# A change to a kernel

A Trainium2 kernel in raw Bass for eight cores. Each change is traced through the code before it is run; then its result is given, and at the end why.

## The inputs

From the reference program:

~~~python
kernel_name = 'mk_seq_postln_d1_jaxref_1024_752de4'
def setup_inputs(seed: int = 0):
    np.random.seed(seed)
    _w = jnp.asarray
    def _L0_attn_setup():
        import jax, jax.numpy as jnp
        import numpy as np
        D_MODEL = 1024
        B, S = (4, 4096)
        def _linear_scan(x_scan, a):
            def combine(l, r):
                al, xl = l
                ar, xr = r
                return (al * ar, ar * xl + xr)
            _, h = jax.lax.associative_scan(combine, (a, x_scan), axis=1)
            return h
        key = jax.random.key(seed)
        ks = jax.random.split(key, 4)
        scale = 1.0 / np.sqrt(D_MODEL)
        return {'x': jax.random.normal(ks[0], (B, S, D_MODEL), dtype=jnp.float32), 'Wg': jax.random.normal(ks[1], (D_MODEL, D_MODEL), dtype=jnp.float32) * scale, 'bg': jnp.zeros((D_MODEL,), dtype=jnp.float32), 'Wv': jax.random.normal(ks[2], (D_MODEL, D_MODEL), dtype=jnp.float32) * scale, 'bv': jnp.zeros((D_MODEL,), dtype=jnp.float32), 'Wd': jax.random.normal(ks[3], (D_MODEL, D_MODEL), dtype=jnp.float32) * scale, 'bd': jnp.ones((D_MODEL,), dtype=jnp.float32)}
    _L0_attn_in = _L0_attn_setup()
    def _L0_ffn_setup():
        import jax, jax.numpy as jnp
        import numpy as np
        DIM = 1024
        def _reference_tuple_inner(x, W_r, W_k, W_v, mu_r, mu_k):
            B, T, C = x.shape
            x_prev = jnp.concatenate([jnp.zeros((B, 1, C), x.dtype), x[:, :-1, :]], axis=1)
            xr = mu_r * x + (1.0 - mu_r) * x_prev
            xk = mu_k * x + (1.0 - mu_k) * x_prev
            r = jax.nn.sigmoid(jnp.einsum('btc,dc->btd', xr, W_r))
            k = jnp.einsum('btc,dc->btd', xk, W_k)
            k_act = jnp.square(jax.nn.relu(k))
            out = r * jnp.einsum('btc,dc->btd', k_act, W_v)
            new_state = x[:, -1, :]
            return (out, new_state)
        key = jax.random.key(seed)
        ks = jax.random.split(key, 6)
        B, T, C = (8, 2048, DIM)
        x = jax.random.normal(ks[0], (B, T, C), dtype=jnp.float32)
        s = 1.0 / np.sqrt(C)
        W_r = jax.random.uniform(ks[1], (C, C), jnp.float32, -s, s)
        W_k = jax.random.uniform(ks[2], (C, C), jnp.float32, -s, s)
        W_v = jax.random.uniform(ks[3], (C, C), jnp.float32, -s, s)
        mu_r = jax.random.uniform(ks[4], (C,), jnp.float32)
        mu_k = jax.random.uniform(ks[5], (C,), jnp.float32)
        return {'x': x, 'W_r': W_r, 'W_k': W_k, 'W_v': W_v, 'mu_r': mu_r, 'mu_k': mu_k}
    _L0_ffn_in = _L0_ffn_setup()
    _d = {
        "L0_attn_x": _L0_attn_in["x"],
        "L0_attn_Wg": _L0_attn_in["Wg"],
        "L0_attn_bg": _L0_attn_in["bg"],
        "L0_attn_Wv": _L0_attn_in["Wv"],
        "L0_attn_bv": _L0_attn_in["bv"],
        "L0_attn_Wd": _L0_attn_in["Wd"],
        "L0_attn_bd": _L0_attn_in["bd"],
        "L0_ffn_W_r": _L0_ffn_in["W_r"],
        "L0_ffn_W_k": _L0_ffn_in["W_k"],
        "L0_ffn_W_v": _L0_ffn_in["W_v"],
        "L0_ffn_mu_r": _L0_ffn_in["mu_r"],
        "L0_ffn_mu_k": _L0_ffn_in["mu_k"],
    }
    _x0 = _d["L0_attn_x"]
    _d["L0_attn_x"] = jax.random.normal(jax.random.fold_in(jax.random.key(seed), 1), (8, 4096, 1024), dtype=_x0.dtype)
    del _x0
    return _d
~~~

## The kernel

This version passes the check below. Parts that the changes do not touch are left out, as marked.

~~~python
import contextlib
import numpy as np
import concourse.bass as bass
import concourse.mybir as mybir
from concourse.bass_utils import run_bass_kernel_spmd
F32 = mybir.dt.float32
BF16 = mybir.dt.bfloat16
AF = mybir.ActivationFunctionType
ALU = mybir.AluOpType
D = 1024
NB = 8
T = 8
N = 512
SEQ = T * N
EPS = 1e-5
LAST = T - 1
H = N // 2
UNITS = [(t, k) for t in range(T) for k in range(NB)]
UIDX = {tk: u for u, tk in enumerate(UNITS)}
NU = len(UNITS)
NSLOT = NU + NB * T
END = NSLOT
STAT_AT = {t: 8 * t + 11 for t in range(T)}
STAT_AT.update({T + t: NU + 8 * t + (11 if t < T - 2 else 10) for t in range(T - 1)})
Q_STATS = {s: q for q, s in STAT_AT.items()}
Q_FIRST = {s + 1: q for q, s in STAT_AT.items()}
Q_SECOND = {s + 2: q for q, s in STAT_AT.items()}
Q_THIRD = {s + 3: q for q, s in STAT_AT.items()}
Q_FOURTH = {s + 4: q for q, s in STAT_AT.items()}
SUM_AT = {}
SQ_AT = {}
ADD1_AT = {}
ADD2_AT = {}
ADD3_AT = {}
for t in range(T):
    at = STAT_AT[t]
    free = STAT_AT[t - 1] + 1 if t else 0
    squares = (at - 8, at - 6, at - 3, at - 3)
    for k in range(4):
        SUM_AT.setdefault(max(free, UIDX[(t, 4 + k)] + 1), []).append((t, k))
        SQ_AT.setdefault(squares[k], []).append((t, k))
        if t < LAST:
            SUM_AT.setdefault(NU + 8 * t + 8, []).append((T + t, k))
            SQ_AT.setdefault(NU + 8 * t + (7, 8, 9, 9)[k], []).append((T + t, k))
    ADD1_AT[at - 3] = t
    ADD2_AT[at - 2] = t
    ADD3_AT[at - 1] = t
    if t < LAST:
        ADD1_AT[NU + 8 * t + 8] = T + t
        ADD2_AT[STAT_AT[T + t] - 1] = T + t
        ADD3_AT[STAT_AT[T + t] - 1] = T + t
MIX_AT = {}
for t in range(1, T):
    for k in range(NB):
        at = (2, 2, 3, 3, 4, 4, 5, 5) if t == 1 else (1, 2, 2, 3, 3, 4, 5, 5)
        MIX_AT.setdefault(NU + 8 * (t - 1) + at[k], []).append((t, k))
W_AT = {20 + 3 * i: (i // 4, i % 4) for i in range(12)}
ZUSE = {t: (t % 2, t // 2 + 1) for t in range(T)}
def build_nc():
    nc = bass.Bass("TRN2", target_bir_lowering=False)
    xt = nc.dram_tensor("xt", [T, 2, 128, 4 * N], F32, kind="ExternalInput").ap()
    wg_d = nc.dram_tensor("wg", [NB, 128, 1024], F32, kind="ExternalInput").ap()
    wv_d = nc.dram_tensor("wv", [NB, 128, 1024], F32, kind="ExternalInput").ap()
    wd_d = nc.dram_tensor("wd", [NB, 128, 1024], F32, kind="ExternalInput").ap()
    wr_d = nc.dram_tensor("wr", [NB, 128, 1024], F32, kind="ExternalInput").ap()
    wk_d = nc.dram_tensor("wk", [NB, 128, 1024], F32, kind="ExternalInput").ap()
    wo_d = nc.dram_tensor("wvf", [NB, 128, 1024], F32, kind="ExternalInput").ap()
    bpk_d = nc.dram_tensor("bpk", [128, 40], F32, kind="ExternalInput").ap()
    yt = nc.dram_tensor("yt", [T, 128, NB * N], F32, kind="ExternalOutput").ap()
    y1d = nc.dram_tensor("y1d", [128, NB * SEQ], F32, kind="Internal").ap()
    y1d3 = y1d.rearrange("p (k n) -> p k n", k=NB)
    es = contextlib.ExitStack()
    with es:
        def sb(name, shape, dt, stack=es):
            return stack.enter_context(nc.sbuf_tensor(name, shape, dt))
        wrb = sb("wrb", [128, 8192], BF16)
        wkb = sb("wkb", [128, 8192], BF16)
        wob = sb("wob", [128, 8192], BF16)
        z0 = sb("z0", [128, NB * (N + 1)], F32)
        z1 = sb("z1", [128, NB * (N + 1)], F32)
        xbf = [sb("xbf0", [128, NB * N], BF16), sb("xbf1", [128, NB * N], BF16)]
        xra = sb("xra", [128, NB * N], BF16)
        y1a = sb("y1a", [128, NB * (N + 1)], F32)
        muy = sb("muy", [128, 2 * N], F32)
        omu = sb("omu", [128, 16], F32)
        zs = sb("zs", [128, 4 * N], BF16)
# ... lines 87 to 90 left out
        bpk = sb("bpk_s", [128, 40], F32)
        ones = sb("ones", [128, 128], BF16)
# ... lines 93 to 95 left out
        wgb = sb("wgb", [128, 8192], BF16, part_a)
        wvb = sb("wvb", [128, 8192], BF16, part_a)
        wdb = sb("wdb", [128, 8192], BF16, part_a)
        xres = sb("xres", [128, 4 * N], F32, part_a)
        sg = sb("sg", [128, 2 * N], F32, part_a)
# ... lines 101 to 107 left out
        bank = [es.enter_context(nc.psum_tensor(f"b{i}", [128, N], F32)) for i in range(6)]
        psm = es.enter_context(nc.psum_tensor("psm", [128, N], F32))
        psq = es.enter_context(nc.psum_tensor("psq", [128, N], F32))
        def sem(name):
            return es.enter_context(nc.semaphore(name))
        s_const, s_bpk = sem("const"), sem("bpk_in")
        s_wa = [[sem(f"w{g}{k}_in") for g in "gvd"] for k in range(NB)]
        s_xf = [sem(f"xf{k}_in") for k in range(NB)]
        s_xc = sem("x0_cast")
        s_wr, s_wk, s_wo = sem("wr_in"), sem("wk_in"), sem("wo_in")
        s_xbf = [sem(f"xbf{i}_in") for i in range(3)]
        s_xres = [sem(f"xres{i}_in") for i in range(4)]
        s_st = [[sem(f"z{i}_out{h}") for h in range(2)] for i in range(2)]
        s_y1 = [sem(f"y1_{k}_in") for k in range(NB)]
        s_yo = [[sem(f"y{i}_out{h}") for h in range(2)] for i in range(2)]
        s_trio, s_grp, s_stat = sem("trio"), sem("grp"), sem("stat")
        s_sg, s_tv, s_sd = sem("sg_done"), sem("tv_done"), sem("sd_done")
        s_msq, s_rs, s_zq = sem("msq"), sem("rs"), sem("zq_done")
        s_rl, s_kab, s_r = sem("rl_done"), sem("kab_done"), sem("r_done")
        s_xs, s_scan, s_var, s_sub, s_app = sem("xs"), sem("scan"), sem("var_done"), sem("sub"), sem("app")
        s_myk, s_myr, s_xk, s_xr, s_om = sem("muy_k"), sem("muy_r"), sem("xk_mix"), sem("xr_mix"), sem("om")
        s_aff, s_car, s_z, s_zs, s_res = sem("aff"), sem("car"), sem("z_add"), sem("zs_done"), sem("res_add")
        s_rend, s_zsv, s_end_st, s_end_sq = sem("res_end"), sem("zs_end"), sem("end_stat"), sem("end_msq")
        s_end_var, s_end_ln, s_end_rs = sem("end_var"), sem("end_ln"), sem("end_rs")
        s_end_sub, s_end_app, s_end_out = sem("end_sub"), sem("end_app"), sem("end_out")
        s_omu, s_zero = sem("omu"), sem("y1_zero")
        s_add1, s_add2, s_add3, s_zqs = sem("sq_add1"), sem("sq_add2"), sem("sq_add3"), sem("zqs_done")
        block = es.enter_context(nc.Block())
        zqb = zq[:, :].bitcast(BF16)
        xf = y1a[:, 0:NB * N]
        y1buf = [y1a, z0]
        xk = [xra, xbf[1]]
        xr = [xbf[0], xrb]
        xin = [xbf[0], xbf[1], xra]
        def blk(t, k):
            return t[:, k * N:(k + 1) * N]
        def ring(t, i, n):
            return t[:, (i % n) * N:(i % n + 1) * N]
        def zcols(q, lo, hi):
            if q >= T:
                return rb[(q - T) % 2][:, lo * N:hi * N]
            return (z0, z1)[ZUSE[q][0]][:, lo * N:hi * N]
        def z3(q, h):
            return zcols(q, 4 * h, 4 * h + 4).rearrange("p (k n) -> p k n", k=4)
        def y1now(t, k):
            return y1buf[t % 2][:, k * (N + 1) + 1:(k + 1) * (N + 1)]
        def half1(k, h):
            first = k * (N + 1) + 1 + h * H
            return y1buf[LAST % 2][:, first:first + H]
        def y1prev(t, k):
            return y1buf[t % 2][:, k * (N + 1):k * (N + 1) + N]
        rend = rb[LAST % 2]
        endv = var
        pm = (psm, bank[(24 * LAST + 32) % 6])
        pq = (psq, bank[(24 * LAST + 33) % 6])
        def cols(h):
            return slice(h * H, (h + 1) * H)
        def half(t, k, h):
            return t[:, k * N + h * H:k * N + (h + 1) * H]
        def halves(t, k, n, h):
            return t[:, k * N:(k + n) * N].rearrange("p (k n) -> p k n", k=n)[:, :, h * H:(h + 1) * H]
        def over4(t):
            return bass.AP(t, 0, [[N, 128], [0, 4], [1, H]])
        mean4 = bass.AP(psm, 0, [[N, 128], [0, 4], [1, N]])
        rstd4 = bass.AP(psq, 0, [[N, 128], [0, 4], [1, N]])
        def wt(w, k, kc):
            return w[:, (k * 8 + kc) * 128:(k * 8 + kc + 1) * 128]
        @block.sync
        def _(sp):
            for k in range(NB):
                sp.dma_start(out=blk(xf, k), in_=xt[0, k // 4][:, (k % 4) * N:(k % 4 + 1) * N]).then_inc(s_xf[k], 16)
            sp.dma_start(out=bpk[:, :], in_=bpk_d).then_inc(s_bpk, 16)
            def load_res(u):
                t, k = UNITS[u]
                sp.wait_ge(s_z, u - 3 if u >= 12 else u - 7)
                sp.dma_start(out=ring(xres, u, 4), in_=xt[t, k // 4][:, (k % 4) * N:(k % 4 + 1) * N]).then_inc(s_xres[u % 4], 16)
            def load_y1(t, k):
                b, n = ZUSE[t]
                sp.wait_ge(s_st[b][k // 4], 16 * n)
                if t == 0:
                    sp.wait_ge(s_zero, 1)
                    sp.dma_start(out=y1now(0, k), in_=y1d3[:, k, 0:N]).then_inc(s_y1[k], 16)
                    return
                b, n = ZUSE[t - 1]
                sp.wait_ge(s_st[b][k // 4], 16 * n)
                if t == 1:
                    sp.wait_ge(s_st[0][0], 16 * ZUSE[6][1])
                    sp.wait_ge(s_st[0][1], 16 * ZUSE[6][1])
                else:
                    sp.wait_ge(s_res, 8 * (t - 2) + k + 1)
                sp.dma_start(out=y1buf[t % 2][:, k * (N + 1):(k + 1) * (N + 1)],
                             in_=y1d3[:, k, t * N - 1:(t + 1) * N]).then_inc(s_y1[k], 16)
            def store(q, h):
                sp.wait_ge(s_app, 2 * q + h + 1)
                if q < T:
                    sp.dma_start(out=y1d3[:, 4 * h:4 * h + 4, q * N:(q + 1) * N],
                                 in_=z3(q, h)).then_inc(s_st[ZUSE[q][0]][h], 16)
                else:
                    sp.dma_start(out=yt[q - T][:, 4 * h * N:(4 * h + 4) * N],
                                 in_=zcols(q, 4 * h, 4 * h + 4)).then_inc(s_yo[(q - T) % 2][h], 16)
            for s in range(END):
                if 8 <= s + 3 < NU:
                    load_res(s + 3)
                if s in Q_THIRD:
                    store(Q_THIRD[s], 0)
                if s in Q_FOURTH:
                    store(Q_FOURTH[s], 1)
                if s == 44:
                    for k in range(NB):
                        load_y1(0, k)
                if s == NU - 1:
                    for k in range(NB):
                        load_y1(1, k)
                if s >= NU + 7:
                    t, j = (s - NU - 7) // 8 + 2, (s - NU - 7) % 8
                    if t < T and j < 3:
                        for k in ((0, 1), (2, 3, 4), (5, 6, 7))[j]:
                            load_y1(t, k)
            yl = yt[LAST].rearrange("p (k n) -> p k n", k=NB)
            for h in range(2):
                for j in range(2):
                    sp.wait_ge(s_end_app, 2 * h + j + 1)
                    sp.dma_start(out=yl[:, 4 * j:4 * j + 4, cols(h)],
                                 in_=halves(rend, 4 * j, 4, h)).then_inc(s_end_out, 16)
            for i in range(2):
                for h in range(2):
                    sp.wait_ge(s_yo[i][h], 16 * (T // 2 - i))
            sp.wait_ge(s_end_out, 64)
        @block.gpsimd
        def _(g):
            def load_x(t, h):
                if t >= 3:
                    last = UIDX[(t - 3, NB - 1)]
                    g.wait_ge(s_trio, 3 * last + 3)
                g.dma_start(out=xin[t % 3][:, 4 * h * N:(4 * h + 4) * N], in_=xt[t, h]).then_inc(s_xbf[t % 3], 16)
            def load_wa(k):
                cols = slice(k * 1024, (k + 1) * 1024)
                g.dma_start(out=wgb[:, cols], in_=wg_d[k]).then_inc(s_wa[k][0], 16)
                g.dma_start(out=wvb[:, cols], in_=wv_d[k]).then_inc(s_wa[k][1], 16)
                g.dma_start(out=wdb[:, cols], in_=wd_d[k]).then_inc(s_wa[k][2], 16)
            load_wa(0)
            g.wait_ge(s_xf[4], 16)
            for k in range(1, 4):
                load_wa(k)
            def affine(u):
                g.wait_ge(s_sd, u + 1)
                g.tensor_scalar(out=ring(aa, u, 2), in0=ring(aa, u, 2), scalar1=0.998, scalar2=0.001,
                                op0=ALU.mult, op1=ALU.add).then_inc(s_aff, 1)
            def z_add(u):
                t, k = UNITS[u]
                g.wait_ge(s_scan, u + 1)
                zb = zcols(t, k, k + 1)
                g.tensor_copy(out=carry[:, k:k + 1], in_=zb[:, N - 1:N]).then_inc(s_car, 1)
                g.wait_ge(s_car, u + 1)
                if t == 0:
                    residual = blk(xf, k)
                else:
                    g.wait_ge(s_xres[u % 4], 16 * (u // 4 - 1))
                    residual = ring(xres, u, 4)
                g.tensor_tensor(out=zb, in0=zb, in1=residual, op=ALU.add).then_inc(s_z, 1)
            def pair_sum(q, k):
                if q < T:
                    g.wait_ge(s_z, UIDX[(q, 4 + k)] + 1)
                else:
                    g.wait_ge(s_res, 8 * (q - T) + 4 + k + 1)
                if q >= 1:
                    g.wait_ge(s_stat, q)
                g.tensor_tensor(out=blk(zs, k), in0=zcols(q, k, k + 1), in1=zcols(q, 4 + k, 5 + k),
                                op=ALU.add).then_inc(s_zs, 1)
            def res_add(t, k):
                g.wait_ge(s_om, 8 * t + k + 1)
                zb = blk(rb[t % 2], k)
                g.tensor_tensor(out=zb, in0=zb, in1=y1now(t, k), op=ALU.add).then_inc(s_res, 1)
            for s in range(END):
# ... lines 282 to 285 left out
                if NU < s <= NSLOT:
                    t, j = (s - 1 - NU) // 8, (s - 1 - NU) % 8
                    for i in range(3 * j, 3 * j + 3):
                        if i >= 16 and t < LAST:
                            res_add(t, i - 16)
                for q, k in SUM_AT.get(s, ()):
                    pair_sum(q, k)
                if s in (0, 1, 3, 4):
                    load_wa({0: 4, 1: 5, 3: 6, 4: 7}[s])
                if s in (2, 6, 9, 17, 25, 33, 41):
                    t = {2: 1, 6: 2, 9: 3, 17: 4, 25: 5, 33: 6, 41: 7}[s]
                    load_x(t, 0)
                    load_x(t, 1)
                if s == 12:
                    g.wait_ge(s_z, 8)
                    g.memset(bass.AP(y1a, 0, [[NB * (N + 1), 128], [N + 1, NB]]), 0.0).then_inc(s_zero, 1)
                if s in W_AT:
                    of, c = W_AT[s]
                    cols_c = slice(c * 2048, (c + 1) * 2048)
                    if of == 0:
                        g.dma_start(out=wrb[:, cols_c].rearrange("p (k n) -> p k n", k=2), in_=wr_d[2 * c:2 * c + 2].rearrange("k p n -> p k n")).then_inc(s_wr, 16)
                    elif of == 1:
                        g.dma_start(out=wob[:, cols_c].rearrange("p (k n) -> p k n", k=2), in_=wo_d[2 * c:2 * c + 2].rearrange("k p n -> p k n")).then_inc(s_wo, 16)
                    else:
                        g.dma_start(out=wkb[:, cols_c].rearrange("p (k n) -> p k n", k=2), in_=wk_d[2 * c:2 * c + 2].rearrange("k p n -> p k n")).then_inc(s_wk, 16)
            def res_half(j):
                h, k = j // 8, j % 8
                g.wait_ge(s_om, 8 * LAST + j + 1)
                zb = half(rend, k, h)
                g.tensor_tensor(out=zb, in0=zb, in1=half1(k, h), op=ALU.add).then_inc(s_res, 1)
            def pair_half(h, k):
                g.wait_ge(s_res, 8 * LAST + 8 * h + 4 + k + 1)
                g.tensor_tensor(out=half(zs, k, h), in0=half(rend, k, h), in1=half(rend, 4 + k, h),
                                op=ALU.add).then_inc(s_zs, 1)
            for h in range(2):
                for k in range(NB - h):
                    res_half(8 * h + k)
                    if h == 1 and 4 <= k < 6:
                        pair_half(h, k - 4)
        @block.scalar
        def _(a):
            a.wait_ge(s_bpk, 16)
            a.wait_ge(s_const, 4)
            def evac(u):
                t, k = UNITS[u]
                b = 3 * (u % 2)
                if u >= 2:
                    a.wait_ge(s_scan, u - 1)
                a.wait_ge(s_trio, 3 * u + 1)
                a.activation(out=ring(sg, u, 2), in_=bank[b][:, :], func=AF.Sigmoid,
                             bias=bpk[:, k:k + 1]).then_inc(s_sg, 1)
                a.wait_ge(s_trio, 3 * u + 2)
                a.activation(out=bank[b + 1][:, :], in_=bank[b + 1][:, :], func=AF.Tanh,
                             bias=bpk[:, 8 + k:9 + k]).then_inc(s_tv, 1)
                a.wait_ge(s_trio, 3 * u + 3)
                a.activation(out=ring(aa, u, 2), in_=bank[b + 2][:, :], func=AF.Sigmoid,
                             bias=bpk[:, 16 + k:17 + k]).then_inc(s_sd, 1)
            def square(q, p):
                if q < T:
                    a.wait_ge(s_z, UIDX[(q, 2 * p + 1)] + 1)
                else:
                    a.wait_ge(s_res, 8 * (q - T) + 2 * p + 2)
                if p >= 2:
                    a.wait_ge(s_add1, q + 1)
                elif q >= 1:
                    a.wait_ge(s_zqs, q)
                a.activation(out=zq[:, (p % 2) * 2 * N:(p % 2 + 1) * 2 * N], in_=zcols(q, 2 * p, 2 * p + 2),
                             func=AF.Square).then_inc(s_zq, 1)
            def square_mean(q):
                a.wait_ge(s_stat, q + 1)
                a.activation(out=var[:, :], in_=psm[:, :], func=AF.Square).then_inc(s_msq, 1)
            def rstd(q):
                a.wait_ge(s_var, q + 1)
                a.activation(out=var[:, :], in_=var[:, :], func=AF.Ln, bias=eps[:, 0:1]).then_inc(s_msq, 1)
                a.wait_ge(s_msq, 2 * q + 2)
                a.activation(out=psq[:, :], in_=var[:, :], func=AF.Exp, scale=-0.5).then_inc(s_rs, 1)
            def relu(n):
                t, k = n // 8, n % 8
                gidx = 24 * t + k
                a.wait_ge(s_grp, gidx + 1)
                if n >= 2:
                    a.wait_ge(s_kab, n - 1)
                else:
                    a.wait_ge(s_scan, NU)
                a.activation(out=ring(rl, n, 2), in_=bank[gidx % 6][:, :], func=AF.Relu).then_inc(s_rl, 1)
            def relu_square(n):
                t, k = n // 8, n % 8
                a.wait_ge(s_rl, n + 1)
                if t >= 2:
                    a.wait_ge(s_grp, 24 * (t - 2) + 24)
                a.activation(out=blk(kab[t % 2], k), in_=ring(rl, n, 2), func=AF.Square).then_inc(s_kab, 1)
            def gate(n):
                t, k = n // 8, n % 8
                gidx = 24 * t + 8 + k
                a.wait_ge(s_grp, gidx + 1)
                if t >= 2:
                    a.wait_ge(s_yo[t % 2][k // 4], 16 * (t // 2))
                a.activation(out=blk(rb[t % 2], k), in_=bank[gidx % 6][:, :], func=AF.Sigmoid).then_inc(s_r, 1)
            def muy_k(t, k):
                a.wait_ge(s_y1[k], 16 * (t + 1))
                if t == 1 and k < 2:
                    a.wait_ge(s_xr, 8)
                elif 8 * t + k >= 2:
                    a.wait_ge(s_xk, 8 * t + k - 1)
                a.activation(out=ring(muy, k, 2), in_=y1now(t, k), func=AF.Copy,
                             scale=bpk[:, 32 + k:33 + k]).then_inc(s_myk, 1)
            def muy_r(t, k):
                a.wait_ge(s_y1[k], 16 * (t + 1))
                if t == 0 and k < 2:
                    a.wait_ge(s_xk, 8)
                elif t == 1 and k < 2:
                    a.wait_ge(s_scan, NU)
                else:
                    a.wait_ge(s_xr, 8 * t + k - 1)
                a.activation(out=ring(muy2 if t else muy, k, 2), in_=y1now(t, k), func=AF.Copy,
                             scale=bpk[:, 24 + k:25 + k]).then_inc(s_myr, 1)
            for s in range(END):
                if s in Q_FIRST:
# ... lines 404 to 428 left out
            def square_half(h, k, n, added, count):
                a.wait_ge(added, count)
                if h == 0 and k == 0:
                    a.wait_ge(s_stat, 2 * T - 1)
                a.activation(out=halves(zqb, k, n, h), in_=halves(rend, k, n, h), func=AF.Square).then_inc(s_zq, 1)
            def statistics(h):
                a.wait_ge(s_end_st, h + 1)
                a.activation(out=endv[:, cols(h)], in_=pm[h][:, 0:H], func=AF.Square).then_inc(s_end_sq, 1)
                a.wait_ge(s_end_var, h + 1)
                a.activation(out=endv[:, cols(h)], in_=endv[:, cols(h)], func=AF.Ln,
                             bias=eps[:, 0:1]).then_inc(s_end_ln, 1)
                a.wait_ge(s_end_ln, h + 1)
                a.activation(out=pq[h][:, 0:H], in_=endv[:, cols(h)], func=AF.Exp,
                             scale=-0.5).then_inc(s_end_rs, 1)
# ... lines 443 to 450 left out
        @block.vector
        def _(v):
            v.memset(ones[:, :], 1.0 / D).then_inc(s_const, 1)
            v.memset(zs[:, 0:N], 0.0).then_inc(s_const, 1)
            v.memset(carry[:, :], 0.0).then_inc(s_const, 1)
            v.memset(eps[:, :], EPS).then_inc(s_const, 1)
            for k in range(NB):
                v.wait_ge(s_xf[k], 16)
                v.tensor_copy(out=blk(xbf[0], k), in_=blk(xf, k)).then_inc(s_xc, 1)
            v.wait_ge(s_bpk, 16)
            v.wait_ge(s_const, 4)
            v.tensor_scalar(out=omu[:, :], in0=bpk[:, 24:40], scalar1=-1.0, scalar2=1.0,
                            op0=ALU.mult, op1=ALU.add).then_inc(s_omu, 1)
            v.wait_ge(s_omu, 1)
            def product(u):
                b = 3 * (u % 2)
                v.wait_ge(s_sg, u + 1)
                v.wait_ge(s_tv, u + 1)
                v.tensor_tensor(out=ring(sg, u, 2), in0=ring(sg, u, 2), in1=bank[b + 1][:, :],
                                op=ALU.mult).then_inc(s_xs, 1)
            def scan(u):
                t, k = UNITS[u]
                v.wait_ge(s_aff, u + 1)
                v.wait_ge(s_xs, u + 1)
                if t >= 1:
                    v.wait_ge(s_car, UIDX[(t - 1, k)] + 1)
                b, n = ZUSE[t]
                if n >= 2:
                    v.wait_ge(s_st[b][k // 4], 16 * (n - 1))
                v.tensor_tensor_scan(out=zcols(t, k, k + 1), data0=ring(aa, u, 2), data1=ring(sg, u, 2),
                                     initial=carry[:, k:k + 1], op0=ALU.mult, op1=ALU.add).then_inc(s_scan, 1)
            def variance(q):
                v.wait_ge(s_msq, 2 * q + 1)
                v.tensor_tensor(out=var[:, :], in0=psq[:, :], in1=var[:, :],
                                op=ALU.subtract).then_inc(s_var, 1)
            def centre(q, h):
                v.wait_ge(s_zs, 4 * q + 4)
                v.wait_ge(s_zq, 4 * q + 4)
                v.tensor_tensor(out=z3(q, h), in0=z3(q, h), in1=mean4, op=ALU.subtract).then_inc(s_sub, 1)
            def scale(q, h):
                v.wait_ge(s_rs, q + 1)
                v.wait_ge(s_sub, 2 * q + h + 1)
                v.tensor_tensor(out=z3(q, h), in0=z3(q, h), in1=rstd4, op=ALU.mult).then_inc(s_app, 1)
            def add_first(q):
                v.wait_ge(s_zq, 4 * q + 2)
                v.tensor_tensor(out=acc[:, :], in0=zq[:, 0:2 * N], in1=zq[:, 2 * N:4 * N],
                                op=ALU.add).then_inc(s_add1, 1)
            def add_second(q):
                v.wait_ge(s_zq, 4 * q + 4)
                v.tensor_tensor(out=zq[:, 0:2 * N], in0=zq[:, 0:2 * N], in1=zq[:, 2 * N:4 * N],
                                op=ALU.add).then_inc(s_add2, 1)
            def add_third(q):
                v.wait_ge(s_add2, q + 1)
                v.tensor_tensor(out=acc[:, :], in0=acc[:, :], in1=zq[:, 0:2 * N], op=ALU.add).then_inc(s_add3, 1)
                v.wait_ge(s_add3, q + 1)
                if q >= 1:
                    v.wait_ge(s_stat, q)
                v.tensor_tensor(out=zqs[:, :], in0=acc[:, 0:N], in1=acc[:, N:2 * N],
                                op=ALU.add).then_inc(s_zqs, 1)
            def mix_k(t, k):
                v.wait_ge(s_myk, 8 * t + k + 1)
                if t == 0:
                    v.wait_ge(s_zero, 1)
                if t < 2:
                    v.wait_ge(s_trio, 3 * UIDX[((5, 7)[t], NB - 1)] + 3)
                else:
                    v.wait_ge(s_grp, 24 * (t - 2) + 8)
                v.scalar_tensor_tensor(out=blk(xk[t % 2], k), in0=y1prev(t, k), scalar=omu[:, 8 + k:9 + k],
                                       in1=ring(muy, k, 2), op0=ALU.mult, op1=ALU.add).then_inc(s_xk, 1)
            def mix_r(t, k):
                v.wait_ge(s_myr, 8 * t + k + 1)
                if t == 0:
                    v.wait_ge(s_trio, 3 * UIDX[(6, NB - 1)] + 3)
                elif t == 1:
                    v.wait_ge(s_z, NU)
                else:
                    v.wait_ge(s_grp, 24 * (t - 2) + 16)
                v.scalar_tensor_tensor(out=blk(xr[t % 2], k), in0=y1prev(t, k), scalar=omu[:, k:k + 1],
                                       in1=ring(muy2 if t else muy, k, 2), op0=ALU.mult,
                                       op1=ALU.add).then_inc(s_xr, 1)
            def gated(t, k):
                gidx = 24 * t + 16 + k
                v.wait_ge(s_r, 8 * t + k + 1)
                v.wait_ge(s_grp, gidx + 1)
                zb = blk(rb[t % 2], k)
                v.tensor_tensor(out=zb, in0=zb, in1=bank[gidx % 6][:, :], op=ALU.mult).then_inc(s_om, 1)
            for s in range(END):
                if s in ADD1_AT and s < NU + 8:
                    add_first(ADD1_AT[s])
                if s in ADD2_AT and s < NU + 8:
                    add_second(ADD2_AT[s])
                if s in ADD3_AT and s < NU + 8:
                    add_third(ADD3_AT[s])
                if s in Q_FIRST:
                    variance(Q_FIRST[s])
                if s < NU:
                    product(s)
                    scan(s)
                elif s < NSLOT:
                    t, j = (s - NU) // 8, (s - NU) % 8
                    for i in range(3 * j, 3 * j + 3):
                        if i >= 16 and t < LAST:
                            gated(t, i - 16)
                if s in Q_FIRST:
# ... lines 555 to 574 left out
            def gated_half(j):
                h, k = j // 8, j % 8
                v.wait_ge(s_r, 8 * LAST + k + 1)
                v.wait_ge(s_grp, 24 * LAST + 16 + j + 1)
                zb = half(rend, k, h)
                v.tensor_tensor(out=zb, in0=zb, in1=bank[(24 * LAST + 16 + j) % 6][:, 0:H],
                                op=ALU.mult).then_inc(s_om, 1)
            def variance_half(h):
                v.wait_ge(s_end_sq, h + 1)
                v.tensor_tensor(out=endv[:, cols(h)], in0=pq[h][:, 0:H], in1=endv[:, cols(h)],
                                op=ALU.subtract).then_inc(s_end_var, 1)
            def centre_half(h, j):
                zb = halves(rend, 4 * j, 4, h)
                v.tensor_tensor(out=zb, in0=zb, in1=over4(pm[h]), op=ALU.subtract).then_inc(s_end_sub, 1)
            def scale_half(h, j):
                v.wait_ge(s_end_rs, h + 1)
                v.wait_ge(s_end_sub, 2 * h + j + 1)
                zb = halves(rend, 4 * j, 4, h)
                v.tensor_tensor(out=zb, in0=zb, in1=over4(pq[h]), op=ALU.mult).then_inc(s_end_app, 1)
            def pair_first(k):
                v.wait_ge(s_res, 8 * LAST + 4 + k + 1)
                if k == 0:
                    v.wait_ge(s_stat, 2 * T - 1)
                v.tensor_tensor(out=half(zs, k, 0), in0=half(rend, k, 0), in1=half(rend, 4 + k, 0),
                                op=ALU.add).then_inc(s_zsv, 1)
# ... lines 600 to 617 left out
            v.wait_ge(s_res, 8 * LAST + 15)
            v.tensor_tensor(out=half(zs, 2, 1), in0=half(rend, 2, 1), in1=half(rend, 6, 1),
                            op=ALU.add).then_inc(s_zsv, 1)
            v.wait_ge(s_rend, 1)
            v.tensor_tensor(out=half(zs, 3, 1), in0=half(rend, 3, 1), in1=half(rend, 7, 1),
                            op=ALU.add).then_inc(s_zsv, 1)
            scale_half(0, 1)
            variance_half(1)
            centre_half(1, 0)
            centre_half(1, 1)
            scale_half(1, 0)
            scale_half(1, 1)
        @block.tensor
        def _(p):
            p.wait_ge(s_const, 4)
            for _ in range(36):
                p.matmul(out=psm[:, :], lhsT=ones[:, :], rhs=zs[:, 0:N], start=True, stop=True)
            def trio(u):
                t, k = UNITS[u]
                b = 3 * (u % 2)
                if u == 0:
                    for kc in range(NB):
                        p.wait_ge(s_xc, kc + 1)
                        for gi, w in enumerate((wgb, wvb, wdb)):
                            if kc == 0:
                                p.wait_ge(s_wa[0][gi], 16)
                            mm = p.matmul(out=bank[gi][:, :], lhsT=wt(w, 0, kc), rhs=blk(xin[0], kc),
                                          start=(kc == 0), stop=(kc == NB - 1))
                            if kc == NB - 1:
                                mm.then_inc(s_trio, 1)
                    return
                if t >= 1 and k == 0:
                    p.wait_ge(s_xbf[t % 3], 32 * (t // 3 + (t % 3 != 0)))
                for gi, (w, freed) in enumerate(((wgb, s_sg), (wvb, s_xs), (wdb, s_sd))):
                    if t == 0:
                        p.wait_ge(s_wa[k][gi], 16)
                    if u >= 2:
                        p.wait_ge(freed, u - 1)
                    for kc in range(NB):
                        mm = p.matmul(out=bank[b + gi][:, :], lhsT=wt(w, k, kc), rhs=blk(xin[t % 3], kc),
                                      start=(kc == 0), stop=(kc == NB - 1))
                    mm.then_inc(s_trio, 1)
            def group(t, i):
                gidx = 24 * t + i
                kind, k = i // 8, i % 8
                old = gidx - 6
                if old < 0:
                    u = NU - 2 + gidx // 3
                    p.wait_ge((s_sg, s_xs, s_sd)[gidx % 3], u + 1)
                else:
                    p.wait_ge((s_rl, s_r, s_om)[old % 24 // 8], 8 * (old // 24) + old % 8 + 1)
                w = (wkb, wrb, wob)[kind]
# ... lines 670 to 672 left out
                for kc in range(NB):
                    if kind == 0 and k == 0:
                        p.wait_ge(s_xk, 8 * t + kc + 1)
                    if kind == 1 and k == 0:
                        p.wait_ge(s_xr, 8 * t + kc + 1)
                    if kind == 2 and k == 0:
                        p.wait_ge(s_kab, 8 * t + kc + 1)
                    mm = p.matmul(out=bank[gidx % 6][:, :], lhsT=wt(w, k, kc), rhs=blk(rhs, kc),
                                  start=(kc == 0), stop=(kc == NB - 1))
                mm.then_inc(s_grp, 1)
            def stats(q):
                if q >= 1:
                    p.wait_ge(s_app, 2 * q)
                for k in range(4):
                    p.wait_ge(s_zs, 4 * q + k + 1)
                    p.matmul(out=psm[:, :], lhsT=ones[:, :], rhs=blk(zs, k), start=(k == 0), stop=(k == 3))
                p.wait_ge(s_zqs, q + 1)
                p.matmul(out=psq[:, :], lhsT=ones[:, :], rhs=zqs[:, :], start=True, stop=True).then_inc(s_stat, 1)
            for s in range(END):
                if s < NU:
# ... lines 693 to 700 left out
            def out_half(j):
# ... lines 702 to 707 left out
                for kc in range(NB):
                    if j == 0:
                        p.wait_ge(s_kab, 8 * LAST + kc + 1)
                    mm = p.matmul(out=bank[gidx % 6][:, 0:H], lhsT=wt(wob, k, kc), rhs=half(kab[LAST % 2], kc, h),
                                  start=(kc == 0), stop=(kc == NB - 1))
                mm.then_inc(s_grp, 1)
            def stat_half(h):
                if h == 0:
# ... lines 716 to 732 left out
                for k in range(NB - 2 * h, NB):
                    p.wait_ge(s_zq, sums + 4 + k - 2)
                    mm = p.matmul(out=pq[h][:, 0:H], lhsT=ones[:, :], rhs=half(zqb, k, h), start=False,
                                  stop=(k == NB - 1))
                mm.then_inc(s_end_st, 1)
            for j in range(11):
                out_half(j)
# ... lines 740 to 744 left out
def slab_lin(w):
    return np.ascontiguousarray(
        np.asarray(w, np.float32).reshape(8, 128, 8, 128)
        .transpose(2, 1, 0, 3).reshape(NB, 128, 1024))
def kernel(L0_attn_x, L0_attn_Wg, L0_attn_bg, L0_attn_Wv, L0_attn_bv, L0_attn_Wd,
           L0_attn_bd, L0_ffn_W_r, L0_ffn_W_k, L0_ffn_W_v, L0_ffn_mu_r, L0_ffn_mu_k):
    x = np.asarray(L0_attn_x, dtype=np.float32)
    B = x.shape[0]
    packs = [np.asarray(a, np.float32).reshape(NB, 128).T
             for a in (L0_attn_bg, L0_attn_bv, L0_attn_bd, L0_ffn_mu_r, L0_ffn_mu_k)]
    bpk = np.ascontiguousarray(np.concatenate(packs, axis=1))
# ... lines 756 to 777 left out
~~~

## The check

Each version is built for the chip and then run in the instruction-level simulator with its race detector on. The run must end, and the outputs must be finite and agree with the reference within bounds. A version can fail by a data race, a semaphore race, a deadlock, NaN or inf, wrong values, a read of memory that it has not written, or a refusal by the build. The simulator fills memory that was never written with NaN and refuses most reads of bytes that still belong to an earlier tile. The race detector takes semaphore waits and drains, with what follows from them, as order. Queue order serves between TensorE's matmuls and transposes, except in the row-tile case below; on another engine it does not order a compute instruction's write after an earlier compute instruction's read, whatever the distance. It also counts as data races, when nothing orders them, two engines on one PSUM bank and 32-partition quadrant, reads included; two matmuls from different row tiles of one tiling mode into one bank and quadrant; and two Pool instructions in which different Q7 cores both read or both write the same 16 partitions, the cores being counted from each operand's start partition. A wait on an engine's compute instruction covers its earlier compute instructions. Most reads of SBUF or PSUM bytes last written under another tensor's name are refused, padding included.

## Change 1, to the kernel above

~~~diff
--- before.py
+++ after.py
@@ -15,12 +15,15 @@
 EPS = 1e-5
 LAST = T - 1
 H = N // 2
-UNITS = [(t, k) for t in range(T) for k in range(NB)]
+UNITS = [(0, 0), (0, 1), (1, 0), (1, 1), (0, 2), (1, 2), (0, 3), (0, 4), (0, 5), (0, 6), (0, 7),
+         (1, 3), (1, 4), (1, 5), (1, 6), (1, 7)]
+UNITS += [(t, k) for t in range(2, T) for k in range(NB)]
 UIDX = {tk: u for u, tk in enumerate(UNITS)}
 NU = len(UNITS)
 NSLOT = NU + NB * T
 END = NSLOT
-STAT_AT = {t: 8 * t + 11 for t in range(T)}
+STAT_AT = {0: 14, 1: 20}
+STAT_AT.update({t: 8 * t + 11 for t in range(2, T)})
 STAT_AT.update({T + t: NU + 8 * t + (11 if t < T - 2 else 10) for t in range(T - 1)})
 Q_STATS = {s: q for q, s in STAT_AT.items()}
 Q_FIRST = {s + 1: q for q, s in STAT_AT.items()}
@@ -35,7 +38,7 @@
 for t in range(T):
     at = STAT_AT[t]
     free = STAT_AT[t - 1] + 1 if t else 0
-    squares = (at - 8, at - 6, at - 3, at - 3)
+    squares = (at - 6, at - 5, at - 3, at - 3) if t == 1 else (at - 8, at - 6, at - 3, at - 3)
     for k in range(4):
         SUM_AT.setdefault(max(free, UIDX[(t, 4 + k)] + 1), []).append((t, k))
         SQ_AT.setdefault(squares[k], []).append((t, k))
@@ -111,9 +114,11 @@
         def sem(name):
             return es.enter_context(nc.semaphore(name))
         s_const, s_bpk = sem("const"), sem("bpk_in")
-        s_wa = [[sem(f"w{g}{k}_in") for g in "gvd"] for k in range(NB)]
-        s_xf = [sem(f"xf{k}_in") for k in range(NB)]
-        s_xc = sem("x0_cast")
+        s_wa = {k: [sem(f"w{g}{k}_in") for g in "gvd"] for k in range(2, NB)}
+        s_xf = [[sem(f"xf{t}_{k}_in") for k in range(NB)] for t in range(2)]
+        s_wf = [[sem(f"wf{h}_{g}_in") for g in "gvd"] for h in range(2)]
+        s_wf1 = [sem(f"wone_{g}_in") for g in "gvd"]
+        s_xc, s_wc = [sem("x0_cast"), sem("x1_cast")], sem("w_cast")
         s_wr, s_wk, s_wo = sem("wr_in"), sem("wk_in"), sem("wo_in")
         s_xbf = [sem(f"xbf{i}_in") for i in range(3)]
         s_xres = [sem(f"xres{i}_in") for i in range(4)]
@@ -134,7 +139,9 @@
         s_add1, s_add2, s_add3, s_zqs = sem("sq_add1"), sem("sq_add2"), sem("sq_add3"), sem("zqs_done")
         block = es.enter_context(nc.Block())
         zqb = zq[:, :].bitcast(BF16)
-        xf = y1a[:, 0:NB * N]
+        xf = [y1a[:, 0:NB * N], wrb[:, :].bitcast(F32)]
+        wf = wob[:, :].bitcast(F32)
+        wf1 = wkb[:, :].bitcast(F32)
         y1buf = [y1a, z0]
         xk = [xra, xbf[1]]
         xr = [xbf[0], xrb]
@@ -174,12 +181,16 @@
             return w[:, (k * 8 + kc) * 128:(k * 8 + kc + 1) * 128]
         @block.sync
         def _(sp):
-            for k in range(NB):
-                sp.dma_start(out=blk(xf, k), in_=xt[0, k // 4][:, (k % 4) * N:(k % 4 + 1) * N]).then_inc(s_xf[k], 16)
-            sp.dma_start(out=bpk[:, :], in_=bpk_d).then_inc(s_bpk, 16)
+            def load_first(t):
+                for k in range(NB):
+                    sp.dma_start(out=blk(xf[t], k),
+                                 in_=xt[t, k // 4][:, (k % 4) * N:(k % 4 + 1) * N]).then_inc(s_xf[t][k], 16)
+            load_first(0)
+            sp.wait_ge(s_wf1[1], 16)
+            load_first(1)
             def load_res(u):
                 t, k = UNITS[u]
-                sp.wait_ge(s_z, u - 3 if u >= 12 else u - 7)
+                sp.wait_ge(s_z, u - 3 if u >= 20 else u - 7)
                 sp.dma_start(out=ring(xres, u, 4), in_=xt[t, k // 4][:, (k % 4) * N:(k % 4 + 1) * N]).then_inc(s_xres[u % 4], 16)
             def load_y1(t, k):
                 b, n = ZUSE[t]
@@ -206,7 +217,7 @@
                     sp.dma_start(out=yt[q - T][:, 4 * h * N:(4 * h + 4) * N],
                                  in_=zcols(q, 4 * h, 4 * h + 4)).then_inc(s_yo[(q - T) % 2][h], 16)
             for s in range(END):
-                if 8 <= s + 3 < NU:
+                if 16 <= s + 3 < NU:
                     load_res(s + 3)
                 if s in Q_THIRD:
                     store(Q_THIRD[s], 0)
@@ -245,10 +256,9 @@
                 g.dma_start(out=wgb[:, cols], in_=wg_d[k]).then_inc(s_wa[k][0], 16)
                 g.dma_start(out=wvb[:, cols], in_=wv_d[k]).then_inc(s_wa[k][1], 16)
                 g.dma_start(out=wdb[:, cols], in_=wd_d[k]).then_inc(s_wa[k][2], 16)
-            load_wa(0)
-            g.wait_ge(s_xf[4], 16)
-            for k in range(1, 4):
-                load_wa(k)
+            g.wait_ge(s_xf[1][4], 16)
+            load_wa(2)
+            load_wa(3)
             def affine(u):
                 g.wait_ge(s_sd, u + 1)
                 g.tensor_scalar(out=ring(aa, u, 2), in0=ring(aa, u, 2), scalar1=0.998, scalar2=0.001,
@@ -259,10 +269,10 @@
                 zb = zcols(t, k, k + 1)
                 g.tensor_copy(out=carry[:, k:k + 1], in_=zb[:, N - 1:N]).then_inc(s_car, 1)
                 g.wait_ge(s_car, u + 1)
-                if t == 0:
-                    residual = blk(xf, k)
-                else:
-                    g.wait_ge(s_xres[u % 4], 16 * (u // 4 - 1))
+                if t < 2:
+                    residual = blk(xf[t], k)
+                else:
+                    g.wait_ge(s_xres[u % 4], 16 * (u // 4 - 3))
                     residual = ring(xres, u, 4)
                 g.tensor_tensor(out=zb, in0=zb, in1=residual, op=ALU.add).then_inc(s_z, 1)
             def pair_sum(q, k):
@@ -290,23 +300,29 @@
                             res_add(t, i - 16)
                 for q, k in SUM_AT.get(s, ()):
                     pair_sum(q, k)
-                if s in (0, 1, 3, 4):
-                    load_wa({0: 4, 1: 5, 3: 6, 4: 7}[s])
-                if s in (2, 6, 9, 17, 25, 33, 41):
-                    t = {2: 1, 6: 2, 9: 3, 17: 4, 25: 5, 33: 6, 41: 7}[s]
+                if s < 4:
+                    load_wa(4 + s)
+                if s in (5, 12, 17, 25, 33, 41):
+                    t = {5: 2, 12: 3, 17: 4, 25: 5, 33: 6, 41: 7}[s]
                     load_x(t, 0)
                     load_x(t, 1)
                 if s == 12:
-                    g.wait_ge(s_z, 8)
+                    g.wait_ge(s_z, UIDX[(0, NB - 1)] + 1)
                     g.memset(bass.AP(y1a, 0, [[NB * (N + 1), 128], [N + 1, NB]]), 0.0).then_inc(s_zero, 1)
                 if s in W_AT:
                     of, c = W_AT[s]
                     cols_c = slice(c * 2048, (c + 1) * 2048)
                     if of == 0:
+                        if c == 0:
+                            g.wait_ge(s_z, UIDX[(1, NB - 1)] + 1)
                         g.dma_start(out=wrb[:, cols_c].rearrange("p (k n) -> p k n", k=2), in_=wr_d[2 * c:2 * c + 2].rearrange("k p n -> p k n")).then_inc(s_wr, 16)
                     elif of == 1:
+                        if c == 0:
+                            g.wait_ge(s_wc, 6)
                         g.dma_start(out=wob[:, cols_c].rearrange("p (k n) -> p k n", k=2), in_=wo_d[2 * c:2 * c + 2].rearrange("k p n -> p k n")).then_inc(s_wo, 16)
                     else:
+                        if c == 0:
+                            g.wait_ge(s_wc, 9)
                         g.dma_start(out=wkb[:, cols_c].rearrange("p (k n) -> p k n", k=2), in_=wk_d[2 * c:2 * c + 2].rearrange("k p n -> p k n")).then_inc(s_wk, 16)
             def res_half(j):
                 h, k = j // 8, j % 8
@@ -324,6 +340,13 @@
                         pair_half(h, k - 4)
         @block.scalar
         def _(a):
+            a.dma_start(out=bpk[:, :], in_=bpk_d).then_inc(s_bpk, 16)
+            for h in range(2):
+                for gi, w in enumerate((wg_d, wv_d, wd_d)):
+                    a.dma_start(out=blk(wf, 3 * h + gi), in_=w[0][:, h * N:(h + 1) * N]).then_inc(s_wf[h][gi], 16)
+            a.wait_ge(s_xf[0][5], 16)
+            for gi, w in enumerate((wg_d, wv_d, wd_d)):
+                a.dma_start(out=wf1[:, gi * 1024:(gi + 1) * 1024], in_=w[1]).then_inc(s_wf1[gi], 16)
             a.wait_ge(s_bpk, 16)
             a.wait_ge(s_const, 4)
             def evac(u):
@@ -454,9 +477,26 @@
             v.memset(zs[:, 0:N], 0.0).then_inc(s_const, 1)
             v.memset(carry[:, :], 0.0).then_inc(s_const, 1)
             v.memset(eps[:, :], EPS).then_inc(s_const, 1)
-            for k in range(NB):
-                v.wait_ge(s_xf[k], 16)
-                v.tensor_copy(out=blk(xbf[0], k), in_=blk(xf, k)).then_inc(s_xc, 1)
+            def cast_x(t, k):
+                v.wait_ge(s_xf[t][k], 16)
+                v.tensor_copy(out=blk(xbf[t], k), in_=blk(xf[t], k)).then_inc(s_xc[t], 1)
+            def cast_w(gi, h):
+                w = (wgb, wvb, wdb)[gi]
+                v.wait_ge(s_wf[h][gi], 16)
+                v.tensor_copy(out=w[:, h * N:(h + 1) * N], in_=blk(wf, 3 * h + gi)).then_inc(s_wc, 1)
+            def cast_w1(gi):
+                w = (wgb, wvb, wdb)[gi]
+                v.wait_ge(s_wf1[gi], 16)
+                v.tensor_copy(out=w[:, 1024:2048], in_=wf1[:, gi * 1024:(gi + 1) * 1024]).then_inc(s_wc, 1)
+            cast_x(0, 0)
+            for gi in range(3):
+                cast_w(gi, 0)
+            for k in range(1, 4):
+                cast_x(0, k)
+            for gi in range(3):
+                cast_w(gi, 1)
+            for k in range(4, NB):
+                cast_x(0, k)
             v.wait_ge(s_bpk, 16)
             v.wait_ge(s_const, 4)
             v.tensor_scalar(out=omu[:, :], in0=bpk[:, 24:40], scalar1=-1.0, scalar2=1.0,
@@ -534,7 +574,20 @@
                 v.wait_ge(s_grp, gidx + 1)
                 zb = blk(rb[t % 2], k)
                 v.tensor_tensor(out=zb, in0=zb, in1=bank[gidx % 6][:, :], op=ALU.mult).then_inc(s_om, 1)
-            for s in range(END):
+            cast_w1(0)
+            product(0)
+            cast_w1(1)
+            cast_w1(2)
+            scan(0)
+            cast_x(1, 0)
+            cast_x(1, 1)
+            product(1)
+            cast_x(1, 2)
+            cast_x(1, 3)
+            scan(1)
+            for k in range(4, NB):
+                cast_x(1, k)
+            for s in range(2, END):
                 if s in ADD1_AT and s < NU + 8:
                     add_first(ADD1_AT[s])
                 if s in ADD2_AT and s < NU + 8:
@@ -630,26 +683,33 @@
         @block.tensor
         def _(p):
             p.wait_ge(s_const, 4)
-            for _ in range(36):
+            for _ in range(16):
                 p.matmul(out=psm[:, :], lhsT=ones[:, :], rhs=zs[:, 0:N], start=True, stop=True)
             def trio(u):
                 t, k = UNITS[u]
                 b = 3 * (u % 2)
-                if u == 0:
+                if k == 0 and t < 2:
                     for kc in range(NB):
-                        p.wait_ge(s_xc, kc + 1)
-                        for gi, w in enumerate((wgb, wvb, wdb)):
-                            if kc == 0:
-                                p.wait_ge(s_wa[0][gi], 16)
-                            mm = p.matmul(out=bank[gi][:, :], lhsT=wt(w, 0, kc), rhs=blk(xin[0], kc),
+                        p.wait_ge(s_xc[t], kc + 1)
+                        for gi, (w, freed) in enumerate(((wgb, s_sg), (wvb, s_xs), (wdb, s_sd))):
+                            if t == 0 and kc % 4 == 0:
+                                p.wait_ge(s_wc, 3 * (kc // 4) + gi + 1)
+                            if t == 1 and kc == 0:
+                                p.wait_ge(freed, u - 1)
+                            mm = p.matmul(out=bank[b + gi][:, :], lhsT=wt(w, 0, kc), rhs=blk(xin[t], kc),
                                           start=(kc == 0), stop=(kc == NB - 1))
                             if kc == NB - 1:
                                 mm.then_inc(s_trio, 1)
+                        if t == 0 and kc < 6:
+                            for _ in range(2):
+                                p.matmul(out=psm[:, :], lhsT=ones[:, :], rhs=zs[:, 0:N], start=True, stop=True)
                     return
-                if t >= 1 and k == 0:
-                    p.wait_ge(s_xbf[t % 3], 32 * (t // 3 + (t % 3 != 0)))
+                if t >= 2 and k == 0:
+                    p.wait_ge(s_xbf[t % 3], 32 * (t // 3 + (t % 3 == 2)))
                 for gi, (w, freed) in enumerate(((wgb, s_sg), (wvb, s_xs), (wdb, s_sd))):
-                    if t == 0:
+                    if t == 0 and k == 1:
+                        p.wait_ge(s_wc, 6 + gi + 1)
+                    elif t == 0:
                         p.wait_ge(s_wa[k][gi], 16)
                     if u >= 2:
                         p.wait_ge(freed, u - 1)
~~~

### Trace

1. The diff in order.
   - UNITS starts (0,0),(0,1),(1,0),(1,1),(0,2),(1,2),(0,3)…(0,7),(1,3)…(1,7), then t≥2 in the plain order. STAT_AT[0]=14, STAT_AT[1]=20. The square slots for q=1 move.
   - Semaphores: s_wa becomes a dict for k≥2; s_xf is doubled; s_wf, s_wf1, s_wc are new; s_xc becomes a pair.
   - Aliases: xf[1] on wrb, wf on wob, wf1 on wkb.
   - sync: load_first(0), a wait, load_first(1). load_res has threshold 20 and begins at u=16.
   - gpsimd: weight loads 0 and 1 go, load_x slots move, the residual for t<2 comes from xf[t], and waits stand before the wr/wo/wk loads.
   - scalar: DMAs for bpk, wf and wf1.
   - vector: cast_x, cast_w, cast_w1, with slots 0 and 1 unrolled by hand.
   - tensor: fewer warm-up matmuls plus some in trio(0), an interleaved trio for (1,0), and new waits.

2. UNITS in numbers: (0,7) is u=10, (1,0) is u=2, (1,7) is u=15, and (2,0) is u=16. There are 16 entries before t=2, so every unit with t≥2 keeps its old index. NU stays 64.

3. Do the aliases fit? wf and wf1 are 4096 fp32 columns wide. `blk(wf, 3 * h + gi)` ends at 3072, and wf1 ends at 3072. xf[1] takes exactly 4096. DMA and casts use views of one tensor, so the name is the same. The 13 extra semaphores leave about 120 in all, below the 256 on the core, of which some are reserved.

4. Is the start ordered? Vector issues x0 block 0, w half 0 (s_wc 1–3), x0 blocks 1–3, w half 1 (4–6), x0 blocks 4–7, then cast_w1 (7–9).
   - trio(0) waits for gi+1 at kc=0 and for 4+gi at kc=4. Half 0 holds columns 0–511, which are kc 0–3, so this matches.
   - trio(1) waits for 7, 8, 9. cast_w1(0) stands before product(0), which needs only trio(0), and cast_w1(1) and (2) before scan(0). product(1) comes after all three, so no cycle forms here.
   - DMA chain: x0 on sync; scalar waits for s_xf[0][5] and then loads wf1; sync waits for s_wf1[1] and then loads x1; gpsimd waits for s_xf[1][4]. It is acyclic.

5. trio(2), unit (1,0): b=0, and it waits for s_sg, s_xs and s_sd ≥ 1, which evac(0) and product(0) give. Its kc=7 matmuls bring s_trio to 7, 8, 9, as evac(2) expects. s_xc[1] reaches 8 before vector slot 2. Later t=1 units need no weight wait, since (0,k) precedes (1,k) on TensorE. The extra warm-up matmuls write only psm and read zs block 0. pair_sum(0,0) writes that block only after s_z ≥ 8, which follows trio(0) through evac and scan.

6. Reuse of the staging memory. The wr load waits for s_z ≥ 16, after the last read of xf[1] by z_add(15). wo waits for s_wc 6 and wk for s_wc 9, each after its last cast. The y1a memset waits for s_z ≥ 11, covering (0,7). z_add of a t=1 unit reaches the DMA of xf[1] through scan, since vector waited for s_xf[1][k] earlier. All are closed.

7. load_x: t=2 goes to the fresh xra, t=3 waits for s_trio 33 (u=10), and t=4 waits for 48 (u=15). TensorE's counts are 32, 32, 32 for t=2,3,4 and 64 for t=5,6,7, by `t // 3 + (t % 3 == 2)`. They agree with the two DMAs per load.

8. Statistics 0. Squares are at slots 6, 8, 11, 11; square(0,3) needs s_z 11, and z_add(10) stands at slot 11 at the latest. Adds are at 11, 12, 13 and stats(0) at 14. Pair sums are at 8, 9, 10, 11. This is the old spacing, shifted by 3. For q=1, squares are at 14, 15, 17, 17, and square(1,0) needs s_zqs 1 from vector slot 13. Pair sums at 15, 15, 15, 16 need s_stat 1 from slot 14. Closed.

9. The shift moves Q_THIRD for q=0 from 14 to 17, and Q_FOURTH from 15 to 18. Does the reuse of z0 still come late enough? ZUSE[0]=(0,1) and ZUSE[2]=(0,2), so scan(16), unit (2,0), runs `v.wait_ge(s_st[b][k // 4], 16 * (n - 1))`, that is s_st[0][0] ≥ 16. Only store(0,0) can give that, and it now stands in sync slot 17.

10. Sync slot 17 by hand. The first statement is `if 16 <= s + 3 < NU: load_res(s + 3)`, so load_res(20). It runs `sp.wait_ge(s_z, u - 3 if u >= 20 else u - 7)`, that is s_z ≥ 17. Only afterwards comes `if s in Q_THIRD: store(Q_THIRD[s], 0)`.
    - s_z is raised only by z_add, once per unit, so 17 needs z_add(16).
    - z_add(16) waits for `s_scan` ≥ 17, which is scan(16).
    - scan(16) waits for s_st[0][0] ≥ 16, which is store(0,0).
    - store(0,0) stands behind load_res(20) on the sync queue.

    The cycle is closed: sync, gpsimd, vector, sync.

11. Can anything break it? s_st[0][0] has no other source before q=2. Sync's slots 13 to 16 issue load_res(16) to (19) with s_z 9 to 12, which pass, and no store of q=0. In the version before, store(0,0) stood at sync slot 14 behind load_res(17), needing s_z 14, and so passed before scan(16). Steady state: q=2 has its store at slot 30 behind load_res(33), needing s_z 30, while the reuse scan is u=32; that has room. Only the first reuse of z0 fails.

12. There may be a second cycle. Where vector's centre and scale of q=0 stand at slots 15 and 16 is left out; if scale(0,0) follows scan(16), vector also blocks itself. The finding does not need this.

13. Remaining places: xres ring counts are 16·(u//4−3), giving 16 for u=16–19 and 32 for u=20, which agree. Parts of group, out_half and stat_half are left out, but they run only from slot 64 on.

14. Weighing: no race or unwritten read turned up ahead of slot 16. The cycle of step 10 holds on every schedule, since each edge is a printed wait or in-order issue on one queue. The forecast is that the run stops with sync waiting for s_z 17 and vector waiting for s_st[0][0] 16.

Verdict before the run: it deadlocks (chance of passing: 3 in 100).

### Result

The version deadlocked.

~~~text
DeadlockException: Deadlock detected!
simulate(): machine quiescent with 5 timeline(s) still parked — deadlock:
  Core 0: DVE waits for SP, SP waits for PL, PL waits for DVE.
  Core 0: DVE is stuck at I-3171 (EventSemaphore, just before kernel.py:520): z0_out0 (Sem158) is 0 and must be >= 16. SP I-74 (DMACopy, kernel.py:214) would add 16, but comes 3 instructions after I-71, where SP is stuck; 3 more instructions would add to it.
  Core 0: SP is stuck at I-71 (EventSemaphore, just before kernel.py:194): z_add (Sem198) is 16 and must be >= 17. PL I-641 (TensorTensor, kernel.py:277) would add 1, but comes 4 instructions after I-637, where PL is stuck; 47 more instructions would add to it.
  Core 0: PL is stuck at I-637 (EventSemaphore, just before kernel.py:270): scan (Sem187) is 16 and must be >= 17. DVE I-3172 (TensorScalarPtr, kernel.py:520) would add 1, but comes 1 instruction after I-3171, where DVE is stuck; 47 more instructions would add to it.
  Core 0: ACT is stuck at I-1464 (EventSemaphore, just before kernel.py:375): sq_add1 (Sem213) is 1 and must be >= 2. DVE I-3177 (TensorTensor, kernel.py:536) would add 1, but comes 6 instructions after I-3171, where DVE is stuck; 13 more instructions would add to it.
  Core 0: PE is stuck at I-5124 (EventSemaphore, just before kernel.py:717): xs (Sem186) is 17 and must be >= 18. DVE I-3180 (TensorTensor, kernel.py:509) would add 1, but comes 9 instructions after I-3171, where DVE is stuck; 46 more instructions would add to it.
~~~

## Trying a fix

Step 10 found it: SP I-71 wants z_add 17, PL I-637 scan 17, and DVE I-3171 z0_out0 16. I-3173 to I-3175 likely are a scale behind scan(16), as step 12 suspected, so statistics 0 must come one slot earlier; reordering sync alone may not suffice.

~~~diff
--- before.py
+++ after.py
@@ -16,6 +16,6 @@
 LAST = T - 1
 H = N // 2
-UNITS = [(0, 0), (0, 1), (1, 0), (1, 1), (0, 2), (1, 2), (0, 3), (0, 4), (0, 5), (0, 6), (0, 7),
-         (1, 3), (1, 4), (1, 5), (1, 6), (1, 7)]
+UNITS = [(0, 0), (0, 1), (1, 0), (1, 1), (0, 2), (0, 3), (0, 4), (0, 5), (0, 6), (0, 7),
+         (1, 2), (1, 3), (1, 4), (1, 5), (1, 6), (1, 7)]
 UNITS += [(t, k) for t in range(2, T) for k in range(NB)]
 UIDX = {tk: u for u, tk in enumerate(UNITS)}
@@ -23,5 +23,5 @@
 NSLOT = NU + NB * T
 END = NSLOT
-STAT_AT = {0: 14, 1: 20}
+STAT_AT = {0: 13, 1: 20}
 STAT_AT.update({t: 8 * t + 11 for t in range(2, T)})
 STAT_AT.update({T + t: NU + 8 * t + (11 if t < T - 2 else 10) for t in range(T - 1)})
~~~

Unit (0,7) becomes u=9, so squares, adds and statistics 0 keep their spacing one slot earlier. Store(0,0) moves to sync slot 16 behind load_res(19), which needs only s_z 12; a scale in vector slot 15 precedes scan(16). Store(0,1) needs s_z 17 first, but serves scan(20). The UIDX waits follow the new order. The left-out placement of centre and scale, or a race hidden by the deadlock, remains the risk. Chance of passing: 86 in 100.

The patched version deadlocked.

~~~text
DeadlockException: Deadlock detected!
simulate(): machine quiescent with 5 timeline(s) still parked — deadlock:
  Core 0: SP waits for DVE, DVE waits for SP.
  Core 0: SP is stuck at I-71 (EventSemaphore, just before kernel.py:214): app (Sem190) is 0 and must be >= 1. DVE I-3178 (TensorTensor, kernel.py:533) would add 1, but comes 4 instructions after I-3174, where DVE is stuck; 29 more instructions would add to it.
  Core 0: DVE is stuck at I-3174 (EventSemaphore, just before kernel.py:520): z0_out0 (Sem158) is 0 and must be >= 16. SP I-72 (DMACopy, kernel.py:214) would add 16, but comes 1 instruction after I-71, where SP is stuck; 3 more instructions would add to it.
[cut]
~~~

### A second try, on top of the first

The first patch fell short; its cause was wrong on one point. The load_res(20) edge is gone, but I-3173 to I-3175 of the first message were likely a centre. Now SP I-71, store(0,0) in slot 16, wants app 1. DVE I-3178, the scale that gives it, comes after I-3174, where scan(16) wants z0_out0 16. The message is cut there. Q_THIRD is STAT_AT plus 3, so 13 puts the store and that scale in slot 16, and vector issues scan first. The kernel before had slot 14. `STAT_AT = {0: 14, 1: 20}` set this off and 13 kept it. A repair must put scale(0,0) in slot 15, so STAT_AT[0] must be 12. Unit (0,7) at u=9 is added by z_add in Pool slot 10 at the latest, so the last squares must stay in slot 10.

~~~diff
--- before.py
+++ after.py
@@ -23,5 +23,5 @@
 NSLOT = NU + NB * T
 END = NSLOT
-STAT_AT = {0: 13, 1: 20}
+STAT_AT = {0: 12, 1: 20}
 STAT_AT.update({t: 8 * t + 11 for t in range(2, T)})
 STAT_AT.update({T + t: NU + 8 * t + (11 if t < T - 2 else 10) for t in range(T - 1)})
@@ -40,4 +40,6 @@
     free = STAT_AT[t - 1] + 1 if t else 0
     squares = (at - 6, at - 5, at - 3, at - 3) if t == 1 else (at - 8, at - 6, at - 3, at - 3)
+    if t == 0:
+        squares = (at - 7, at - 5, at - 2, at - 2)
     for k in range(4):
         SUM_AT.setdefault(max(free, UIDX[(t, 4 + k)] + 1), []).append((t, k))
~~~

Scale(0,0) now lands in slot 15, ahead of scan(16), and store(0,0) in sync slot 15 behind load_res(18), which needs s_z 11. Squares stay at 5, 7, 10, 10; adds move to 9, 10, 11, and statistics to 12. The new risk is add_second(0) in slot 10 waiting for squares of that slot: these need scan(9) and add_first(0), both earlier on vector. Pair sums of q=1 start at 13, after statistics 0. A race hidden so far remains possible. Chance of passing: 85 in 100.

The patched version passed the check.

The run confirms that the second patch cures the deadlock (simulator only, no chip). Neither hunk nor the `UNITS` reorder was tested alone; unit (1,2) loses its early place.

Both tries guessed at left-out centre, scale and `z_add` lines. "a scale in vector slot 15 precedes scan(16)" is false: the second run puts it behind. "STAT_AT[0] must be 12" holds only with `ZUSE`, the `Q_THIRD` offset and vector's order of scan before scale within a slot kept.

## Why change 1 failed

Each engine block issues in order and each wait is a threshold; the code shows both. `ZUSE` gives tiles 0 and 2 the buffer z0, so what stands ahead of `store(0, 0)`, and whatever supplies its `s_app` count, must not need `scan(16)`.

The change broke this twice. At sync slot 17 the store stood behind `load_res(20)`, whose wait needs `z_add(16)`. The first try removed that edge, and its run showed a second: with `STAT_AT[0]` at 13, `scale(0, 0)` stood behind `scan(16)` on vector. The value 14 places the statistics later still, so the same order very likely lay in the first version, hidden because sync stopped earlier.

Before the change the store stood at sync slot 14, behind a wait for s_z 14, and the buffer was reused only at slot 16.

A chip would hang as well: the Trainium skill's page on debugging hangs names unsatisfiable semaphore waits as a cause (not run).

The trace in hindsight. The forecast of a deadlock was right. Steps 9 to 11 decided it, and steps 9 and 10 hold.

Step 8's "z_add(10) stands at slot 11 at the latest" rested on left-out gpsimd lines. The result shows s_z at 16, so that add did run, but does not show its slot. Step 12's possible second cycle, scale(0,0) behind scan(16), also rested on left-out lines. The first result could not show it, since sync stopped before its s_app wait; the run of the first try did, once the first edge was gone. Its slots 15 and 16 were too early for the scale: the first try's message, with `STAT_AT[0]` at 13, puts `scale(0, 0)` in slot 16, three slots after the statistics, so the value 14 gives slot 17. Step 12 was right that the verdict did not need it, but a repair did. The patched version moves statistics 0 early enough to avoid both cycles.

To carry over. When a change delays the slot of a store that frees a buffer, find the first producer that reuses the buffer and read every wait queued ahead of the store on its engine, and the place of the instruction that feeds the store on its own engine: none may need that producer, stand behind it, or need anything after it.
